# Reworking semaphore waits and step order in a fused GNN plus top-2 expert FFN kernel written in raw Bass

A Trainium2 kernel in raw Bass, reviewed for correctness before it was run.

## The reference

~~~python
import numpy as np
import jax
import jax.numpy as jnp
def _softmax(x, axis=-1):
    return jax.nn.softmax(x, axis=axis)
def _gelu(x):
    return jax.nn.gelu(x, approximate=True)
def _silu(x):
    return jax.nn.silu(x)
def _sigmoid(x):
    return jax.nn.sigmoid(x)
def _layernorm(x, axis=-1, eps=1e-05):
    m = jnp.mean(x, axis=axis, keepdims=True)
    v = jnp.var(x, axis=axis, keepdims=True)
    return (x - m) / jnp.sqrt(v + eps)
def _scatter_add(tgt, idx, src, axis=0):
    return tgt.at[idx].add(src)
def _segment_sum(src, seg, n):
    return jax.ops.segment_sum(src, seg, n)
kernel_name = 'mk_adj_ffn_d1_adj_r2_a2bb0b'
def setup_inputs(seed: int=0):
    np.random.seed(seed)
    _w = jnp.asarray
    def _rec_inputs():
        import jax
        import jax.numpy as jnp
        _gk = jax.random.key(seed)
        x = -0.0002928 + 1 * jax.random.normal(jax.random.fold_in(_gk, 1), (2048, 256), jnp.float32)
        _w = (1.0 + jnp.arange(2048, dtype=jnp.float32)) ** (-0.5)
        _w = _w / _w.mean()
        _pij = jnp.clip(0.00195312 * _w[:, None] * _w[None, :], 0.0, 1.0)
        _a = jax.random.uniform(jax.random.fold_in(_gk, 2), (2048, 2048)) < _pij
        _a = jnp.logical_or(_a, jnp.eye(2048, dtype=bool))
        _af = _a.astype(jnp.float32)
        _af = _af * jax.random.uniform(jax.random.fold_in(_gk, 3), (2048, 2048), jnp.float32, 0.05, 1)
        adj = _af
        return (x, adj)
    x, adj = _rec_inputs()
    def _L0_gnn_setup():
        import jax, jax.numpy as jnp
        import numpy as np
        N = 4096
        DIN = 256
        DOUT = 256
        key = jax.random.key(seed)
        k1, k2, k3 = jax.random.split(key, 3)
        x = jax.random.normal(k1, (N, DIN), dtype=jnp.float32)
        adj = jax.random.uniform(k2, (N, N), dtype=jnp.float32)
        W = jax.random.normal(k3, (DIN, DOUT), dtype=jnp.float32) * (1.0 / np.sqrt(DIN))
        b = jnp.zeros((DOUT,), dtype=jnp.float32)
        return {'x': x, 'adj': adj, 'W': W, 'b': b}
    _L0_gnn_all = _L0_gnn_setup()
    _L0_gnn_in = {k: v for k, v in _L0_gnn_all.items() if k in ('W', 'b')}
    del _L0_gnn_all
    def _L0_ffn_setup():
        import jax, jax.numpy as jnp
        import numpy as np
        TOP_K = 2
        key = jax.random.key(seed)
        ks = jax.random.split(key, 4)
        B, S, D, H, E = (2, 2048, 256, 1024, 8)
        scale_in = 1.0 / np.sqrt(D)
        scale_h = 1.0 / np.sqrt(H)
        return {'x': jax.random.normal(ks[0], (B, S, D), dtype=jnp.float32), 'gate_w': jax.random.normal(ks[1], (D, E), dtype=jnp.float32) * scale_in, 'gate_b': jnp.zeros((E,), dtype=jnp.float32), 'w1': jax.random.normal(ks[2], (E, D, H), dtype=jnp.float32) * scale_in, 'b1': jnp.zeros((E, H), dtype=jnp.float32), 'w2': jax.random.normal(ks[3], (E, H, D), dtype=jnp.float32) * scale_h, 'b2': jnp.zeros((E, D), dtype=jnp.float32)}
    _L0_ffn_all = _L0_ffn_setup()
    _L0_ffn_in = {k: v for k, v in _L0_ffn_all.items() if k in ('gate_w', 'gate_b', 'w1', 'b1', 'w2', 'b2')}
    del _L0_ffn_all
    return {'x': x, 'adj': adj, 'L0_gnn_W': _L0_gnn_in['W'], 'L0_gnn_b': _L0_gnn_in['b'], 'L0_ffn_gate_w': _L0_ffn_in['gate_w'], 'L0_ffn_gate_b': _L0_ffn_in['gate_b'], 'L0_ffn_w1': _L0_ffn_in['w1'], 'L0_ffn_b1': _L0_ffn_in['b1'], 'L0_ffn_w2': _L0_ffn_in['w2'], 'L0_ffn_b2': _L0_ffn_in['b2']}
def reference(x, adj, L0_gnn_W, L0_gnn_b, L0_ffn_gate_w, L0_ffn_gate_b, L0_ffn_w1, L0_ffn_b1, L0_ffn_w2, L0_ffn_b2):
    import jax
    import jax.numpy as jnp
    def _L0_gnn_ref(x, adj, W, b):
        import jax, jax.numpy as jnp
        import numpy as np
        N = 4096
        DIN = 256
        DOUT = 256
        rowsum = adj.sum(axis=1)
        d_inv_sqrt = jnp.where(rowsum > 0, rowsum ** (-0.5), 0.0)
        normalized_adj = d_inv_sqrt[:, None] * adj * d_inv_sqrt[None, :]
        support = normalized_adj @ x
        out = support @ W + b
        return jax.nn.relu(out)
    def _L0_ffn_ref(x, gate_w, gate_b, w1, b1, w2, b2):
        import jax, jax.numpy as jnp
        import numpy as np
        TOP_K = 2
        B, S, D = x.shape
        E = gate_w.shape[1]
        flat_x = x.reshape(-1, D)
        gate_logits = flat_x @ gate_w + gate_b
        raw_weights = jax.nn.softmax(gate_logits, axis=-1)
        top_w, top_idx = jax.lax.top_k(raw_weights, TOP_K)
        one_hot = jax.nn.one_hot(top_idx, E, dtype=flat_x.dtype)
        gate_output = (one_hot * top_w[..., None]).sum(axis=-2)
        h = jax.nn.gelu(jnp.einsum('td,edh->teh', flat_x, w1) + b1, approximate=False)
        expert_out = jnp.einsum('teh,ehd->ted', h, w2) + b2
        combined = jnp.einsum('ted,te->td', expert_out, gate_output)
        return combined.reshape(B, S, -1)
    x = x + _L0_gnn_ref(_layernorm(x, axis=-1), adj, L0_gnn_W, L0_gnn_b)
    x = x + _L0_ffn_ref(_layernorm(x, axis=-1)[None], L0_ffn_gate_w, L0_ffn_gate_b, L0_ffn_w1, L0_ffn_b1, L0_ffn_w2, L0_ffn_b2)[0]
    return x
_drawn_inputs = setup_inputs
def setup_inputs(seed=0):
    import zlib
    import numpy as np
    out = dict(_drawn_inputs(seed))
    spreads = {'L0_gnn_b': (0.0, 0.1),
     'L0_ffn_gate_b': (0.0, 0.1),
     'L0_ffn_b1': (0.0, 0.296),
     'L0_ffn_b2': (0.0, 0.1)}
    factors = {}
    for name, (base, spread) in spreads.items():
        noise = np.random.default_rng([zlib.crc32(name.encode()), seed]).standard_normal(out[name].shape)
        drawn = base * np.exp(spread * noise) if base else spread * noise
        out[name] = jnp.asarray(drawn.astype(out[name].dtype))
    for name, factor in factors.items():
        out[name] = (out[name] * factor).astype(out[name].dtype)
    return out
~~~

## The kernel before

This version deadlocked:

~~~text
DeadlockException: Deadlock detected!
simulate(): machine quiescent with 8 timeline(s) still parked — deadlock:
  core 0 I-1993: parked on SemWait { wait: SyncWait { sync_type: semaphore, id: 132, ant_name: Some("rowsum_ready"), wait_mode: sem_ge_imm, wait_value: Some(4), wait_reg: None }, receive_overhead_ns: 7 }
  core 0 I-1995: parked on DeviceAcquire { device: Engine { engine: DVE, component: WAIT_STAGE }, role: OTHER, parts: DeviceParts { mask: 65535, mode: 0 } }
  core 0 I-1997: parked on DeviceAcquire { device: Engine { engine: DVE, component: WAIT_STAGE }, role: OTHER, parts: DeviceParts { mask: 65535, mode: 0 } }
  core 0 I-1999: parked on DeviceAcquire { device: Engine { engine: DVE, component: WAIT_STAGE }, role: OTHER, parts: DeviceParts { mask: 65535, mode: 0 } }
  core 0 I-3927: parked on SemWait { wait: SyncWait { sync_type: semaphore, id: 125, ant_name: Some("xn_ready"), wait_mode: sem_ge_imm, wait_value: Some(5), wait_reg: None }, receive_overhead_ns: 12 }
  core 0 I-477: parked on SemWait { wait: SyncWait { sync_type: semaphore, id: 148, ant_name: Some("slot_ready"), wait_mode: sem_ge_imm, wait_value: Some(1), wait_reg: None }, receive_overhead_ns: 8 }
  core 0 I-717: parked on SemWait { wait: SyncWait { sync_type: semaphore, id: 126, ant_name: Some("xnT_psum"), wait_mode: sem_ge_imm, wait_value: Some(5), wait_reg: None }, receive_overhead_ns: 4 }
[cut]
~~~

~~~python
from contextlib import ExitStack
import concourse.bass as bass
from concourse import mybir
F32, F16, BF16 = mybir.dt.float32, mybir.dt.float16, mybir.dt.bfloat16
I32, U32 = mybir.dt.int32, mybir.dt.uint32
ACT, ALU, AX = mybir.ActivationFunctionType, mybir.AluOpType, mybir.AxisListType
P = 128
N, D, H, E, TOPK = 2048, 256, 1024, 8, 2
T = N // P
KD = D // P
HT = H // P
NT = TOPK * T + E - 1
REGION = N + P
EMPTY = E * REGION
ROW = D + E + 1
GATE0, IDCOL = D, D + E
EPS = 1e-5
XSCALE = 2.0 ** 11
EXPO_MASK = 0x7F800000
EXPO_UNIT = 1 << 23
TOP = 14
RB = 3
U = 4
LOOPS = NT // U
WCOLS = KD * H
def build(nc, t):
    ctx = ExitStack()
    with ctx:
        def sb(name, shape, dt=F32):
            return ctx.enter_context(nc.sbuf_tensor(name, shape, dt))
        def sem(name):
            return ctx.enter_context(nc.semaphore(name))
        arena = sb("arena", [P, T * N])
        x_all = sb("x_all", [P, T, D])
        Y = sb("Y", [P, T, D])
        stage = sb("stage", [P, 2, WCOLS])
        b2r = sb("b2r", [P, E, D])
        gnnb = sb("gnnb", [P, D])
        W = sb("W", [P, KD, D])
        gw = sb("gw", [P, KD, E])
        gb = sb("gb", [P, E])
        b1 = sb("b1", [P, E, HT])
        xn = sb("xn", [P, 2, D])
        xnT = sb("xnT", [P, 2, D])
        x1 = sb("x1", [P, 2, D])
        row = sb("row", [P, RB, ROW])
        red = sb("red", [P, 2, P])
        scratch = sb("scratch", [P, WCOLS // 2])
        pad = sb("pad", [P, ROW])
        identf = sb("identf", [P, P])
        identh = sb("identh", [P, P], F16)
        onesf = sb("onesf", [P, P])
        onesb = sb("onesb", [P, P], BF16)
        before = sb("before", [P, P], BF16)
        eps = sb("eps", [P, 1])
        zero = sb("zero", [P, 1])
        iota8 = sb("iota8", [P, E])
        eoff = sb("eoff", [P, E])
        tokid = sb("tokid", [P, T])
        iotat = sb("iotat", [P, NT])
        stats = sb("stats", [P, T, 6])
        mv = sb("mv", [P, T, 2])
        std = sb("std", [P, T])
        rstd = sb("rstd", [P, T])
        dmax = sb("dmax", [P, T])
        dsq = sb("dsq", [P, T])
        drec = sb("drec", [P, T])
        dinv = sb("dinv", [P, T])
        stats2 = sb("stats2", [P, 2, 6])
        mv2 = sb("mv2", [P, 2, 2])
        std2 = sb("std2", [P, 2, 1])
        rstd2 = sb("rstd2", [P, 2, 1])
        lg = sb("lg", [P, 2, E])
        top8 = sb("top8", [P, 2, E])
        idx8 = sb("idx8", [P, E], U32)
        idxf = sb("idxf", [P, 2])
        oh = sb("oh", [P, 2, TOPK, E])
        mask = sb("mask", [P, 2, E], BF16)
        cum = sb("cum", [P, T + 1, E], BF16)
        negm = sb("negm", [P, 2, 1])
        ex = sb("ex", [P, 2, E])
        sumex = sb("sumex", [P, 2, 1])
        rsum = sb("rsum", [P, 2, 1])
        base = sb("base", [P, E])
        tmp8 = sb("tmp8", [P, TOPK, E])
        slotf = sb("slotf", [P, TOPK])
        slot = sb("slot", [P, RB, TOPK], U32)
        ss = sb("ss", [P, E, 3])
        nsum = sb("nsum", [P, 3])
        ntmp = sb("ntmp", [P, 1])
        nroot = sb("nroot", [P, 3])
        nclip = sb("nclip", [P, 3])
        pw = sb("pw", [P, 3], I32)
        sc = sb("sc", [P, E, 3], I32)
        inv1 = sb("inv1", [P, E])
        inv2 = sb("inv2", [P, E])
        tl = sb("tl", [P, 6, E])
        tli = sb("tli", [P, 2, E], I32)
        etab = sb("etab", [1, NT], I32)
        rtab = sb("rtab", [1, NT], I32)
        ptab = sb("ptab", [1, E], I32)
        idu = sb("idu", [P, U, 1], U32)
        gs = sb("gs", [P, 2, 1])
        PS = ctx.enter_context(nc.psum_tensor("PS", [P, 8, 512], F32))
        arena_h = arena[:, :].bitcast(F16)
        wv = arena_h.rearrange("p (e q n) -> p e q n", e=E, q=4)
        junk = scratch[:, :].bitcast(BF16)
        cmp = scratch[0:1, 0:2 * E * NT].rearrange("p (q e t) -> p q e t", q=2, e=E)
        xflat = x_all[:, :, :].rearrange("p t d -> p (t d)")
        yflat = Y[:, :, :].rearrange("p t d -> p (t d)")
        g = xflat[:, 0:2 * H].rearrange("p (b n) -> p b n", b=2)
        hs = xflat[:, 2 * H:4 * H].bitcast(F16).rearrange("p (b q n) -> p b q n", b=2, q=2)
        xrow = yflat[:, 0:U * ROW].rearrange("p (b n) -> p b n", b=U)
        y0 = U * ROW
        xT = yflat[:, y0:y0 + 2 * D].bitcast(F16).rearrange("p (b n) -> p b n", b=2)
        yout = yflat[:, y0 + 2 * D:y0 + 4 * D].rearrange("p (b n) -> p b n", b=2)
        yb = yflat[:, y0 + 4 * D:y0 + 6 * D].rearrange("p (b n) -> p b n", b=2)
        lin = W[:, 0, :]
        tt = lin[0:1, 0:6 * NT].rearrange("p (q t) -> p q t", q=6)
        xs = nc.dram_tensor("xs", (EMPTY + P, ROW), F32).ap()
        out = t["out"]
        x_in, small_in = sem("x_in"), sem("small_in")
        adj_in = [sem(f"adj_in{i}") for i in range(T)]
        w_in = [sem("w1_in"), sem("w2_in")]
        const_chain, consts = sem("const_chain"), sem("consts")
        dve_chain = sem("dve_chain")
        var_ready, std_ready = sem("var_ready"), sem("std_ready")
        xn_ready, xnT_psum, xnT_ready = sem("xn_ready"), sem("xnT_psum"), sem("xnT_ready")
        Y_psum, Y_ready, Y_scaled = sem("Y_psum"), sem("Y_ready"), sem("Y_scaled")
        red_ready, rowsum_ready = sem("red_ready"), sem("rowsum_ready")
        deg_ready, deg_root = sem("deg_ready"), sem("deg_root")
        agg_ready, lin_done, x1_ready, x1_stored = (
            sem("agg_ready"), sem("lin_done"), sem("x1_ready"), sem("x1_stored"))
        var2_ready, std2_ready = sem("var2_ready"), sem("std2_ready")
        logits_psum, logits_read = sem("logits_psum"), sem("logits_read")
        cum_ready, rank_psum, rank_read = sem("cum_ready"), sem("rank_psum"), sem("rank_read")
        negm_ready, exp_ready = sem("negm_ready"), sem("exp_ready")
        slot_ready, scattered = sem("slot_ready"), sem("scattered")
        squares, norm_psum, norm_sum, norm_root = (
            sem("squares"), sem("norm_psum"), sem("norm_sum"), sem("norm_root"))
        scale_ready, hi_ready, lo_ready = sem("scale_ready"), sem("hi_ready"), sem("lo_ready")
        count_psum, tables, pads_in = sem("count_psum"), sem("tables"), sem("pads_in")
        xrow_in = [sem(f"xrow_in{j}") for j in range(U)]
        xT_psum, xT_ready = sem("xT_psum"), sem("xT_ready")
        h_psum, g_ready, h_hi, h_split = sem("h_psum"), sem("g_ready"), sem("h_hi"), sem("h_split")
        y_psum, yb_ready, gs_ready, y_ready = (
            sem("y_psum"), sem("yb_ready"), sem("gs_ready"), sem("y_ready"))
        added = sem("added")
        pool_step = sem("pool_step")
        act_step, dve_step = sem("act_step"), sem("dve_step")
        block = ctx.enter_context(nc.Block())
        def tiles(body):
            def run(eng):
                for j in range(U):
                    body(0, j)
                with eng.Fori(1, LOOPS) as u:
                    for j in range(U):
                        body(u, j)
                for j in range(NT - U * LOOPS):
                    body(LOOPS, j)
            return run
        def later(u, j, n):
            u, j = u + (j + n) // U, (j + n) % U
            if isinstance(u, int) and U * u + j >= NT:
                return None
            return u, j
        @block.sync
        def _(sp):
            sp.dma_start(x_all[:, :, :], t["x"]).then_inc(x_in, 16)
            for i in range(T):
                sp.dma_start(arena[:, i * N:(i + 1) * N], t["adjT"][i]).then_inc(adj_in[i], 16)
            sp.wait_ge(consts, 1)
            sp.dma_start(xs[EMPTY:EMPTY + P, :], pad[:, :]).then_inc(pads_in, 16)
            sp.dma_start(out[N:N + P, :], pad[:, 0:D]).then_inc(x1_stored, 16)
            def load_expert(e):
                if e:
                    sp.wait_ge(lo_ready, 2 * e)
                sp.dma_start(stage[:, 0, :], t["w1"][e]).then_inc(w_in[0], 16)
                sp.dma_start(stage[:, 1, :], t["w2"][e]).then_inc(w_in[1], 16)
            load_expert(0)
            for i in range(T):
                sp.wait_ge(x1_ready, i + 1)
                sp.dma_start(out[i * P:(i + 1) * P, :], x1[:, i % 2, :]).then_inc(x1_stored, 16)
                if i % 2 and i // 2 + 1 < E:
                    load_expert(i // 2 + 1)
            sp.wait_ge(tables, 1)
            for e in range(E):
                r = sp.value_load(ptab[0:1, e:e + 1], min_val=0, max_val=EMPTY - P)
                sp.dma_start(xs[bass.ds(r, P), :], pad[:, :]).then_inc(pads_in, 16)
            sp.wait_ge(pads_in, 16 * (E + 1))
            sp.wait_ge(scattered, 16 * TOPK * T)
            sp.wait_ge(agg_ready, T)
            def load_rows(u, j):
                if not (isinstance(u, int) and u == 0):
                    sp.wait_ge(added, (u - 1) * U * 16 + (j + 1) * 16)
                r = sp.value_load(rtab[0:1, bass.ds(u * U + j, 1)], min_val=0, max_val=EMPTY)
                sp.dma_start(xrow[:, j, :], xs[bass.ds(r, P), :]).then_inc(xrow_in[j], 16)
            tiles(load_rows)(sp)
        @block.gpsimd
        def _(pool):
            n = [0]
            def link(ins):
                n[0] += 1
                ins.then_inc(const_chain, 1)
                pool.wait_ge(const_chain, n[0])
            pool.memset(identf[:, :], 0.0)
            pool.memset(identh[:, :], 0.0)
            pool.memset(onesf[:, :], 1.0)
            pool.memset(onesb[:, :], 1.0)
            pool.memset(before[:, :], 0.0)
            pool.memset(eps[:, :], EPS)
            pool.memset(zero[:, :], 0.0)
            pool.memset(cum[:, 0, :], 0.0)
            link(pool.memset(pad[:, :], 0.0))
            for m in (identf, identh):
                pool.affine_select(out=m[:, :], in_=m[:, :], compare_op=ALU.not_equal, fill=1.0,
                                   base=0, pattern=[[-1, P]], channel_multiplier=1)
            pool.affine_select(out=before[:, :], in_=before[:, :], compare_op=ALU.is_ge, fill=1.0,
                               base=0, pattern=[[-1, P]], channel_multiplier=1)
            def iota(o, pattern, b, m):
                return pool.iota(o, pattern=pattern, base=b, channel_multiplier=m,
                                 allow_small_or_imprecise_dtypes=True)
            iota(iota8[:, :], [[1, E]], 0, 0)
            iota(eoff[:, :], [[REGION, E]], 0, 0)
            iota(tokid[:, :], [[P, T]], 0, 1)
            iota(iotat[:, :], [[1, NT]], 0, 0)
            iota(pad[:, IDCOL:IDCOL + 1], [[0, 1]], N, 1).then_inc(consts, 1)
            for i in range(T):
                pool.wait_ge(slot_ready, i + 1)
                for k in range(TOPK):
                    pool.indirect_dma_start(
                        xs[:, :], bass.IndirectOffsetOnAxis(ap=slot[:, i % RB, k:k + 1], axis=0),
                        row[:, i % RB, :], None).then_inc(scattered, 16)
            pool.wait_ge(x1_stored, 16 * (T + 1))
            def add_rows(u, j):
                first = isinstance(u, int) and u == 0 and j == 0
                if not first:
                    pool.wait_ge(added, (u * U + j) * 16)
                    pool.sem_inc(pool_step, 1)
                pool.wait_ge(y_ready, u * U + j + 1)
                pool.sem_inc(pool_step, 1)
                pool.indirect_dma_start(
                    out[:, :], bass.IndirectOffsetOnAxis(ap=idu[:, j, :], axis=0),
                    yout[:, j % 2, :], None, compute_op=ALU.add).then_inc(added, 16)
            tiles(add_rows)(pool)
            pool.wait_ge(added, 16 * NT)
        @block.scalar
        def _(act):
            for dst, src in ((W, "W"), (gw, "gate_w"), (b1, "b1"), (b2r, "b2")):
                act.dma_start(dst[:, :, :], t[src]).then_inc(small_in, 16)
            for dst, src in ((gb, "gate_b"), (gnnb, "gnn_b")):
                act.dma_start(dst[:, :], t[src]).then_inc(small_in, 16)
            act.wait_ge(var_ready, 1)
            act.wait_ge(consts, 1)
            act.activation(std[:, :], mv[:, :, 1], ACT.Sqrt, bias=eps[:, :]).then_inc(std_ready, 1)
            def copy_xnT(n):
                act.wait_ge(xnT_psum, n + 1)
                if n >= 2:
                    if n - 2 < T:
                        act.wait_ge(Y_psum, n - 1)
                    else:
                        act.wait_ge(logits_psum, n - T - 1)
                act.activation(xnT[:, n % 2, :], PS[:, 2 + n % 2, 0:D], ACT.Copy)\
                   .then_inc(xnT_ready, 1)
            def copy_Y(i):
                act.wait_ge(Y_psum, i + 1)
                act.activation(Y[:, i, :], PS[:, i % 2, 0:D], ACT.Copy).then_inc(Y_ready, 1)
            def deg(q):
                act.wait_ge(deg_ready, q + 1)
                act.activation(dsq[:, 4 * q:4 * q + 4], dmax[:, 4 * q:4 * q + 4], ACT.Sqrt)\
                   .then_inc(deg_root, 1)
            for i in range(T + 1):
                if i < T:
                    copy_xnT(i)
                if i:
                    copy_Y(i - 1)
            for q in range(4):
                deg(q)
            def square_sums(e):
                if e == 0:
                    act.wait_ge(small_in, 16 * 6)
                for q in range(2):
                    act.wait_ge(w_in[q], 16 * (e + 1))
                    act.activation(junk, stage[:, q, :], ACT.Square,
                                   accum_out=ss[:, e, q:q + 1])
                act.activation(junk[:, 0:HT], b1[:, e, :], ACT.Square,
                               accum_out=ss[:, e, 2:3]).then_inc(squares, 1)
            def norm_roots(e):
                act.wait_ge(norm_sum, e + 1)
                act.activation(nroot[:, :], nsum[:, :], ACT.Sqrt).then_inc(norm_root, 1)
            def hi_parts(e):
                act.wait_ge(scale_ready, e + 1)
                act.wait_ge(agg_ready, 2 * e + 2)
                for q in range(2):
                    act.activation(wv[:, e, 2 * q, :], stage[:, q, :], ACT.Copy,
                                   scale=sc[:, e, q:q + 1].bitcast(F32)).then_inc(hi_ready, 1)
            for i in range(T + 2):
                if i < T:
                    act.wait_ge(var2_ready, i + 1)
                    act.activation(std2[:, i % 2, :], mv2[:, i % 2, 1:2], ACT.Sqrt,
                                   bias=eps[:, :]).then_inc(std2_ready, 1)
                if 1 <= i <= T:
                    copy_xnT(T + i - 1)
                if i % 2 == 0 and i // 2 < E:
                    square_sums(i // 2)
                    norm_roots(i // 2)
                if 1 <= i <= T:
                    act.wait_ge(negm_ready, i)
                    act.activation(ex[:, (i - 1) % 2, :], lg[:, (i - 1) % 2, :], ACT.Exp,
                                   bias=negm[:, (i - 1) % 2, :],
                                   accum_out=sumex[:, (i - 1) % 2, :]).then_inc(exp_ready, 1)
                if i % 2 and i // 2 < E:
                    hi_parts(i // 2)
            def copy_xT(u, j):
                act.wait_ge(xT_psum, u * U + j + 1)
                act.sem_inc(act_step, 1)
                if not (isinstance(u, int) and u * U + j < 2):
                    act.wait_ge(h_psum, 2 * (u * U + j) - 2)
                    act.sem_inc(act_step, 1)
                act.activation(xT[:, j % 2, :], PS[:, 6 + j % 2, 0:D].bitcast(F16), ACT.Copy)\
                   .then_inc(xT_ready, 1)
            def gelus(u, j):
                e = act.value_load(etab[0:1, bass.ds(u * U + j, 1)], min_val=0, max_val=E - 1)
                for q in range(2):
                    act.wait_ge(h_psum, 2 * (u * U + j) + q + 1)
                    act.sem_inc(act_step, 1)
                    if q == 0 and not (isinstance(u, int) and u * U + j < 2):
                        act.wait_ge(h_split, 2 * (u * U + j) - 2)
                        act.sem_inc(act_step, 1)
                    for h in range(q * HT // 2, (q + 1) * HT // 2):
                        last = act.activation(
                            g[:, j % 2, h * P:(h + 1) * P],
                            PS[:, 2 * (j % 2) + q, (h % (HT // 2)) * P:(h % (HT // 2) + 1) * P],
                            ACT.Gelu,
                            bias=b1[:, bass.ds(e, 1), h:h + 1].rearrange("p a b -> p (a b)"),
                            scale=inv1[:, bass.ds(e, 1)])
                    last.then_inc(g_ready, 1)
            act.wait_ge(tables, 1)
            copy_xT(0, 0)
            copy_xT(0, 1)
            gelus(0, 0)
            def body(u, j):
                if nxt := later(u, j, 1):
                    gelus(*nxt)
                if nxt := later(u, j, 2):
                    copy_xT(*nxt)
            tiles(body)(act)
        @block.vector
        def _(dve):
            n = [0]
            def link(ins):
                n[0] += 1
                ins.then_inc(dve_chain, 1)
                dve.wait_ge(dve_chain, n[0])
            dve.wait_ge(x_in, 16)
            for i in range(T):
                last = dve.bn_stats(stats[:, i, :], x_all[:, i, :])
            link(last)
            for i in range(T):
                last = dve.bn_aggr(mv[:, i, :], stats[:, i, :])
            last.then_inc(var_ready, 1)
            dve.wait_ge(std_ready, 1)
            link(dve.reciprocal(rstd[:, :], std[:, :]))
            for i in range(T):
                if i >= 2:
                    dve.wait_ge(xnT_psum, i - 1)
                dve.tensor_scalar(xn[:, i % 2, :], x_all[:, i, :], mv[:, i, 0:1], rstd[:, i:i + 1],
                                  ALU.subtract, ALU.mult).then_inc(xn_ready, 1)
                dve.wait_ge(adj_in[i], 16)
                if i >= 2:
                    dve.wait_ge(rowsum_ready, i - 1)
                dve.tensor_reduce(red[:, i % 2, :],
                                  arena[:, i * N:(i + 1) * N].rearrange("p (k c) -> p c k", k=T),
                                  AX.X, ALU.add).then_inc(red_ready, 1)
                if i % 4 == 3:
                    c = slice(i - 3, i + 1)
                    dve.wait_ge(rowsum_ready, i + 1)
                    dve.tensor_scalar(dmax[:, c], PS[:, 6, c], 2.0 ** -116, None, ALU.max)\
                       .then_inc(deg_ready, 1)
                    dve.wait_ge(deg_root, i // 4 + 1)
                    link(dve.reciprocal(drec[:, c], dsq[:, c]))
                    link(dve.scalar_tensor_tensor(dinv[:, c], PS[:, 6, c], 0.0, drec[:, c],
                                                  ALU.is_gt, ALU.mult))
                    dve.wait_ge(Y_ready, i + 1)
                    for k in range(i - 3, i + 1):
                        dve.tensor_scalar(Y[:, k, :], Y[:, k, :], dinv[:, k:k + 1], None,
                                          ALU.mult).then_inc(Y_scaled, 1)
            dve.wait_ge(small_in, 16 * 6)
            def new_x(i):
                b = i % 2
                dve.wait_ge(agg_ready, i + 1)
                dve.scalar_tensor_tensor(lin[:, :], PS[:, b, 0:D], dinv[:, i:i + 1], gnnb[:, :],
                                         ALU.mult, ALU.add).then_inc(lin_done, 1)
                dve.wait_ge(lin_done, i + 1)
                if i >= 2:
                    dve.wait_ge(x1_stored, 16 * i)
                dve.scalar_tensor_tensor(x1[:, b, :], lin[:, :], 0.0, x_all[:, i, :],
                                         ALU.max, ALU.add).then_inc(x1_ready, 1)
                dve.wait_ge(x1_ready, i + 1)
                link(dve.bn_stats(stats2[:, b, :], x1[:, b, :]))
                dve.bn_aggr(mv2[:, b, :], stats2[:, b, :]).then_inc(var2_ready, 1)
            def normalise(i):
                b = i % 2
                dve.wait_ge(std2_ready, i + 1)
                link(dve.reciprocal(rstd2[:, b, :], std2[:, b, :]))
                dve.wait_ge(xnT_psum, T + i - 1)
                dve.tensor_scalar(xn[:, b, :], x1[:, b, :], mv2[:, b, 0:1], rstd2[:, b, :],
                                  ALU.subtract, ALU.mult).then_inc(xn_ready, 1)
                dve.wait_ge(xn_ready, T + i + 1)
                if i >= RB:
                    dve.wait_ge(scattered, 16 * TOPK * (i - RB + 1))
                words = row[:, i % RB, 0:D].bitcast(F16)
                link(dve.tensor_scalar(words[:, 0:D], xn[:, b, :], XSCALE, None, ALU.mult))
                dve.scalar_tensor_tensor(words[:, D:2 * D], xn[:, b, :], XSCALE, words[:, 0:D],
                                         ALU.mult, ALU.subtract)
                dve.tensor_copy(row[:, i % RB, IDCOL:IDCOL + 1], tokid[:, i:i + 1])
            def choose(i):
                b = i % 2
                dve.wait_ge(logits_psum, i + 1)
                dve.tensor_tensor(lg[:, b, :], PS[:, 4, 0:E], gb[:, :], ALU.add)\
                   .then_inc(logits_read, 1)
                dve.wait_ge(logits_read, i + 1)
                link(dve.max(top8[:, b, :], lg[:, b, :]))
                dve.tensor_scalar(negm[:, b, :], top8[:, b, 0:1], -1.0, None, ALU.mult)\
                   .then_inc(negm_ready, 1)
                link(dve.max_index(idx8[:, :], top8[:, b, :], lg[:, b, :]))
                link(dve.tensor_copy(idxf[:, :], idx8[:, 0:TOPK]))
                for k in range(TOPK):
                    last = dve.tensor_scalar(oh[:, b, k, :], iota8[:, :], idxf[:, k:k + 1], None,
                                             ALU.is_equal)
                link(last)
                link(dve.tensor_tensor(mask[:, b, :], oh[:, b, 0, :], oh[:, b, 1, :], ALU.add))
                dve.tensor_tensor(cum[:, i + 1, :], cum[:, i, :], mask[:, b, :], ALU.add)\
                   .then_inc(cum_ready, 1)
            def gates(i):
                b = i % 2
                dve.wait_ge(exp_ready, i + 1)
                link(dve.reciprocal(rsum[:, b, :], sumex[:, b, :]))
                link(dve.scalar_tensor_tensor(row[:, i % RB, GATE0:GATE0 + E], ex[:, b, :],
                                              rsum[:, b, :], mask[:, b, :], ALU.mult, ALU.mult))
            def slots(i):
                b = i % 2
                dve.wait_ge(rank_psum, i + 1)
                dve.tensor_tensor(base[:, :], PS[:, 5, 0:E], eoff[:, :], ALU.add)\
                   .then_inc(rank_read, 1)
                dve.wait_ge(rank_read, i + 1)
                for k in range(TOPK):
                    last = dve.tensor_tensor_reduce(tmp8[:, k, :], oh[:, b, k, :], base[:, :],
                                                    1.0, 0.0, ALU.mult, ALU.add, slotf[:, k:k + 1])
                link(last)
                if i >= RB:
                    dve.wait_ge(scattered, 16 * TOPK * (i - RB + 1))
                dve.tensor_copy(slot[:, i % RB, :], slotf[:, :]).then_inc(slot_ready, 1)
            def scales(e):
                dve.wait_ge(norm_psum, e + 1)
                link(dve.tensor_scalar(ntmp[:, :], PS[:, 7, 2:3], 2.0, None, ALU.mult))
                dve.tensor_copy(nsum[:, 0:2], PS[:, 7, 0:2])
                dve.scalar_tensor_tensor(nsum[:, 2:3], PS[:, 7, 0:1], 2.0 * D, ntmp[:, :],
                                         ALU.mult, ALU.add).then_inc(norm_sum, 1)
                dve.wait_ge(norm_root, e + 1)
                link(dve.tensor_scalar(nclip[:, :], nroot[:, :], 2.0 ** -60, None, ALU.max))
                link(dve.tensor_scalar(pw[:, :], nclip[:, :].bitcast(I32), EXPO_MASK, None,
                                       ALU.bitwise_and))
                pf = pw[:, :].bitcast(F32)
                dve.tensor_scalar(inv1[:, e:e + 1], pf[:, 0:1], 2.0 ** -TOP / XSCALE, None,
                                  ALU.mult)
                dve.scalar_tensor_tensor(inv2[:, e:e + 1], pf[:, 1:2], 2.0 ** (-2 * TOP),
                                         pf[:, 2:3], ALU.mult, ALU.mult)
                dve.tensor_scalar(sc[:, e, :], pw[:, :], -1.0, float((254 + TOP) * EXPO_UNIT),
                                  ALU.mult, ALU.add).then_inc(scale_ready, 1)
            def lo_parts(e):
                for q in range(2):
                    dve.wait_ge(hi_ready, 2 * e + q + 1)
                    dve.scalar_tensor_tensor(wv[:, e, 2 * q + 1, :], stage[:, q, :],
                                             sc[:, e, q:q + 1].bitcast(F32), wv[:, e, 2 * q, :],
                                             ALU.mult, ALU.subtract).then_inc(lo_ready, 1)
            for i in range(T + 2):
                if i < T:
                    new_x(i)
                if 1 <= i <= T:
                    choose(i - 1)
                if i < T:
                    normalise(i)
                if i >= 2:
                    slots(i - 2)
                if i % 2 == 0 and i // 2 < E:
                    scales(i // 2)
                if 1 <= i <= T:
                    gates(i - 1)
                if i % 2 and i // 2 < E:
                    lo_parts(i // 2)
            dve.wait_ge(count_psum, 1)
            cnt = PS[:, 7, 8:8 + E]
            dve.tensor_scalar(tli[:, 0, :], cnt, float(P - 1), None, ALU.add)
            link(dve.tensor_tensor(ptab[0:1, :], PS[0:1, 7, 8:8 + E], eoff[0:1, :], ALU.add))
            link(dve.tensor_scalar(tli[:, 1, :], tli[:, 0, :], P.bit_length() - 1, None,
                                   ALU.logical_shift_right))
            link(dve.tensor_copy(tl[:, 0, :], tli[:, 1, :]))
            link(dve.tensor_tensor_scan(tl[:, 1, :], onesf[:, 0:E], tl[:, 0, :], 0.0,
                                        ALU.mult, ALU.add))
            for e in range(E):
                dve.tensor_scalar(cmp[:, 0, e, :], iotat[0:1, :], tl[0:1, 1, e:e + 1], None,
                                  ALU.is_ge)
                last = dve.tensor_scalar(cmp[:, 1, e, :], iotat[0:1, :], tl[0:1, 1, e:e + 1],
                                         tl[0:1, 0, e:e + 1], ALU.is_ge, ALU.mult)
            link(last)
            for q in range(2):
                last = dve.tensor_reduce(tt[:, q, :], cmp[:, q, :, :].rearrange("p e t -> p t e"),
                                         AX.X, ALU.add)
            link(last)
            link(dve.tensor_tensor(tt[:, 2, :], iotat[0:1, :], tt[:, 1, :], ALU.subtract))
            link(dve.tensor_scalar(tt[:, 3, :], tt[:, 2, :], float(P), None, ALU.mult))
            link(dve.scalar_tensor_tensor(tt[:, 4, :], tt[:, 0, :], float(REGION), tt[:, 3, :],
                                          ALU.mult, ALU.add))
            dve.tensor_scalar(etab[:, :], tt[:, 0, :], float(E - 1), None, ALU.min)
            dve.tensor_scalar(rtab[:, :], tt[:, 4, :], float(EMPTY), None, ALU.min)\
               .then_inc(tables, 1)
            def split(u, j):
                e = dve.value_load(etab[0:1, bass.ds(u * U + j, 1)], min_val=0, max_val=E - 1)
                s = sc[:, :, :].bitcast(F32)[:, bass.ds(e, 1), 2:3].rearrange("p a b -> p (a b)")
                half = H // 2
                for q in range(2):
                    cols = slice(q * half, (q + 1) * half)
                    dve.wait_ge(g_ready, 2 * (u * U + j) + q + 1)
                    dve.sem_inc(dve_step, 1)
                    if q == 0 and not (isinstance(u, int) and u * U + j < 2):
                        dve.wait_ge(y_psum, u * U + j - 1)
                        dve.sem_inc(dve_step, 1)
                    dve.tensor_scalar(hs[:, j % 2, 0, cols], g[:, j % 2, cols], s, None,
                                      ALU.mult).then_inc(h_hi, 1)
                    dve.wait_ge(h_hi, 2 * (u * U + j) + q + 1)
                    dve.sem_inc(dve_step, 1)
                    dve.scalar_tensor_tensor(hs[:, j % 2, 1, cols], g[:, j % 2, cols], s,
                                             hs[:, j % 2, 0, cols], ALU.mult, ALU.subtract)\
                       .then_inc(h_split, 1)
            def result(u, j):
                tau = u * U + j
                e = dve.value_load(etab[0:1, bass.ds(tau, 1)], min_val=0, max_val=E - 1)
                gate = xrow[:, j, GATE0:GATE0 + E][:, bass.ds(e, 1)]
                dve.wait_ge(xrow_in[j], (u + 1) * 16)
                dve.sem_inc(dve_step, 1)
                if not (isinstance(u, int) and tau < 2):
                    dve.wait_ge(added, (tau - 1) * 16)
                    dve.sem_inc(dve_step, 1)
                dve.tensor_copy(idu[:, j, :], xrow[:, j, IDCOL:IDCOL + 1])
                dve.tensor_tensor(gs[:, j % 2, :], gate, inv2[:, bass.ds(e, 1)], ALU.mult)\
                   .then_inc(gs_ready, 1)
                dve.tensor_scalar(yb[:, j % 2, :],
                                  b2r[:, bass.ds(e, 1), :].rearrange("p a b -> p (a b)"),
                                  gate, None, ALU.mult).then_inc(yb_ready, 1)
                dve.wait_ge(gs_ready, tau + 1)
                dve.sem_inc(dve_step, 1)
                dve.wait_ge(yb_ready, tau + 1)
                dve.sem_inc(dve_step, 1)
                dve.wait_ge(y_psum, tau + 1)
                dve.sem_inc(dve_step, 1)
                dve.scalar_tensor_tensor(yout[:, j % 2, :], PS[:, 4 + j % 2, 0:D], gs[:, j % 2, :],
                                         yb[:, j % 2, :], ALU.mult, ALU.add).then_inc(y_ready, 1)
            split(0, 0)
            def body(u, j):
                if nxt := later(u, j, 1):
                    split(*nxt)
                result(u, j)
            tiles(body)(dve)
        @block.tensor
        def _(pe):
            def transposes(n):
                pe.wait_ge(xn_ready, n + 1)
                if n >= 2:
                    pe.wait_ge(xnT_ready, n - 1)
                for k in range(KD):
                    last = pe.transpose(PS[:, 2 + n % 2, k * P:(k + 1) * P],
                                        xn[:, n % 2, k * P:(k + 1) * P], identf[:, :])
                last.then_inc(xnT_psum, 1)
            def product_W(i):
                pe.wait_ge(xnT_ready, i + 1)
                if i >= 2:
                    pe.wait_ge(Y_ready, i - 1)
                for k in range(KD):
                    last = pe.matmul(PS[:, i % 2, 0:D], xnT[:, i % 2, k * P:(k + 1) * P],
                                     W[:, k, :], start=(k == 0), stop=(k == KD - 1))
                last.then_inc(Y_psum, 1)
            def rowsum(i):
                pe.wait_ge(red_ready, i + 1)
                pe.matmul(PS[:, 6, i:i + 1], red[:, i % 2, :], onesf[:, 0:1], start=True,
                          stop=True).then_inc(rowsum_ready, 1)
            pe.wait_ge(consts, 1)
            pe.wait_ge(small_in, 16 * 6)
            for i in range(T + 1):
                if i < T:
                    transposes(i)
                if i:
                    product_W(i - 1)
                    rowsum(i - 1)
            def adj_product(i, ks):
                if ks[0] == 0:
                    if i >= 2:
                        pe.wait_ge(lin_done, i - 1)
                    if i == 0:
                        pe.wait_ge(Y_ready, T)
                for k in ks:
                    if i == 0:
                        pe.wait_ge(Y_scaled, k + 1)
                    c = i * N + k * P
                    last = pe.matmul(PS[:, i % 2, 0:D], arena[:, c:c + P], Y[:, k, :],
                                     start=(k == 0), stop=(k == T - 1))
                if ks[-1] == T - 1:
                    last.then_inc(agg_ready, 1)
            def logits(i):
                pe.wait_ge(xnT_ready, T + i + 1)
                if i:
                    pe.wait_ge(logits_read, i)
                for k in range(KD):
                    last = pe.matmul(PS[:, 4, 0:E], xnT[:, i % 2, k * P:(k + 1) * P], gw[:, k, :],
                                     start=(k == 0), stop=(k == KD - 1))
                last.then_inc(logits_psum, 1)
            def ranks(i):
                pe.wait_ge(cum_ready, i + 1)
                if i:
                    pe.wait_ge(rank_read, i)
                pe.matmul(PS[:, 5, 0:E], before[:, :], mask[:, i % 2, :], start=True, stop=False)
                pe.matmul(PS[:, 5, 0:E], onesb[:, :], cum[:, i, :], start=False, stop=True)\
                  .then_inc(rank_psum, 1)
            def norms(e):
                pe.wait_ge(squares, e + 1)
                if e:
                    pe.wait_ge(norm_sum, e)
                pe.matmul(PS[:, 7, 0:3], onesf[:, :], ss[:, e, :], start=True, stop=True)\
                  .then_inc(norm_psum, 1)
            for i in range(T + 2):
                if i < T:
                    adj_product(i, range(T // 2))
                if 1 <= i <= T:
                    transposes(T + i - 1)
                if i >= 2:
                    ranks(i - 2)
                if i < T:
                    adj_product(i, range(T // 2, T))
                if i % 2 == 0 and i // 2 < E:
                    norms(i // 2)
                if 1 <= i <= T:
                    logits(i - 1)
            pe.matmul(PS[:, 7, 8:8 + E], onesb[:, :], cum[:, T, :], start=True, stop=True)\
              .then_inc(count_psum, 1)
            pe.wait_ge(rank_read, T)
            pe.wait_ge(lo_ready, 2 * E)
            def expert(u, j):
                return pe.value_load(etab[0:1, bass.ds(u * U + j, 1)], min_val=0, max_val=E - 1)
            def weights(e, q, c, n):
                return wv[:, bass.ds(e, 1), q, c:c + n].rearrange("p a b -> p (a b)")
            def turn_rows(u, j):
                pe.wait_ge(xrow_in[j], (u + 1) * 16)
                if not (isinstance(u, int) and u * U + j < 2):
                    pe.wait_ge(xT_ready, u * U + j - 1)
                words = xrow[:, j, 0:D].bitcast(F16)
                for k in range(2 * KD):
                    last = pe.transpose(PS[:, 6 + j % 2, 0:D].bitcast(F16)[:, k * P:(k + 1) * P],
                                        words[:, k * P:(k + 1) * P], identh[:, :])
                last.then_inc(xT_psum, 1)
            def up(u, j):
                e = expert(u, j)
                pe.wait_ge(xT_ready, u * U + j + 1)
                if not (isinstance(u, int) and u * U + j < 2):
                    pe.wait_ge(g_ready, 2 * (u * U + j) - 2)
                for h in range(HT):
                    o = PS[:, 2 * (j % 2) + h // 4, (h % 4) * P:(h % 4 + 1) * P]
                    for k in range(KD):
                        c = k * H + h * P
                        x_hi = xT[:, j % 2, k * P:(k + 1) * P]
                        x_lo = xT[:, j % 2, (KD + k) * P:(KD + k + 1) * P]
                        pe.matmul(o, weights(e, 0, c, P), x_hi, start=(k == 0), stop=False)
                        pe.matmul(o, weights(e, 0, c, P), x_lo, start=False, stop=False)
                        last = pe.matmul(o, weights(e, 1, c, P), x_hi, start=False,
                                         stop=(k == KD - 1))
                    if h % 4 == 3:
                        last.then_inc(h_psum, 1)
            def down(u, j):
                e = expert(u, j)
                if not (isinstance(u, int) and u * U + j < 2):
                    pe.wait_ge(y_ready, u * U + j - 1)
                o = PS[:, 4 + j % 2, 0:D]
                for h in range(HT):
                    if h % 4 == 0:
                        pe.wait_ge(h_split, 2 * (u * U + j) + h // 4 + 1)
                    h_hi_, h_lo_ = (hs[:, j % 2, q, h * P:(h + 1) * P] for q in range(2))
                    pe.matmul(o, h_hi_, weights(e, 2, h * D, D), start=(h == 0), stop=False)
                    pe.matmul(o, h_hi_, weights(e, 3, h * D, D), start=False, stop=False)
                    last = pe.matmul(o, h_lo_, weights(e, 2, h * D, D), start=False,
                                     stop=(h == HT - 1))
                last.then_inc(y_psum, 1)
            pe.wait_ge(tables, 1)
            turn_rows(0, 0)
            turn_rows(0, 1)
            up(0, 0)
            def body(u, j):
                if nxt := later(u, j, 1):
                    up(*nxt)
                if nxt := later(u, j, 2):
                    turn_rows(*nxt)
                down(u, j)
            tiles(body)(pe)
def kernel(**inputs):
    import numpy as np
    import concourse.bacc as bacc
    from concourse.bass_utils import run_bass_kernel_spmd
    def rows(a, p=P):
        return np.broadcast_to(np.asarray(a).reshape(1, -1), (p, np.asarray(a).size))
    i = {k: np.asarray(v) for k, v in inputs.items()}
    arrays = {
        "x": i["x"].reshape(T, P, D).transpose(1, 0, 2),
        "adjT": i["adj"].reshape(T, P, T, P).transpose(0, 3, 2, 1).reshape(T, P, N),
        "W": i["L0_gnn_W"].reshape(KD, P, D).transpose(1, 0, 2),
        "gnn_b": rows(i["L0_gnn_b"]),
        "gate_w": i["L0_ffn_gate_w"].reshape(KD, P, E).transpose(1, 0, 2),
        "gate_b": rows(i["L0_ffn_gate_b"]),
        "w1": i["L0_ffn_w1"].reshape(E, KD, P, H).transpose(0, 2, 1, 3).reshape(E, P, WCOLS),
        "b1": i["L0_ffn_b1"].reshape(E, HT, P).transpose(2, 0, 1),
        "w2": i["L0_ffn_w2"].reshape(E, HT, P, D).transpose(0, 2, 1, 3).reshape(E, P, WCOLS),
        "b2": rows(i["L0_ffn_b2"]).reshape(P, E, D),
    }
    arrays = {f"{k}_in": np.ascontiguousarray(v) for k, v in arrays.items()}
    nc = bacc.Bacc("TRN2", target_bir_lowering=False, num_devices=1)
    t = {k[:-3]: nc.dram_tensor(k, v.shape, F32, kind="ExternalInput").ap()
         for k, v in arrays.items()}
    t["out"] = nc.dram_tensor("y_out", (N + P, D), F32, kind="ExternalOutput").ap()
    build(nc, t)
    r = run_bass_kernel_spmd(nc, [arrays], core_ids=[0])
    return r.results[0]["y_out"][:N]
~~~

## The change

The kernel normalises the tokens, aggregates them over a degree-scaled adjacency, routes each token to two of eight experts through DRAM row buckets, and adds the expert results back with accumulating DMAs. This revision moves the degree steps of the Vector and Scalar engines to one tile after the group they close, so the Tensor engine can reach the row sums they wait for. It also gives the `x1` stores one semaphore per buffer, counts the pad-row store in `pads_in`, chains the writes to `junk` through `squares`, and makes the Vector engine wait for its own tables before it loads from them.

~~~diff
--- before.py
+++ after.py
@@ -129,9 +129,9 @@
         Y_psum, Y_ready, Y_scaled = sem("Y_psum"), sem("Y_ready"), sem("Y_scaled")
         red_ready, rowsum_ready = sem("red_ready"), sem("rowsum_ready")
         deg_ready, deg_root = sem("deg_ready"), sem("deg_root")
         agg_ready, lin_done, x1_ready, x1_stored = (
-            sem("agg_ready"), sem("lin_done"), sem("x1_ready"), sem("x1_stored"))
+            sem("agg_ready"), sem("lin_done"), sem("x1_ready"), [sem("x1_stored0"), sem("x1_stored1")])
         var2_ready, std2_ready = sem("var2_ready"), sem("std2_ready")
         logits_psum, logits_read = sem("logits_psum"), sem("logits_read")
         cum_ready, rank_psum, rank_read = sem("cum_ready"), sem("rank_psum"), sem("rank_read")
         negm_ready, exp_ready = sem("negm_ready"), sem("exp_ready")
@@ -170,25 +170,26 @@
             for i in range(T):
                 sp.dma_start(arena[:, i * N:(i + 1) * N], t["adjT"][i]).then_inc(adj_in[i], 16)
             sp.wait_ge(consts, 1)
             sp.dma_start(xs[EMPTY:EMPTY + P, :], pad[:, :]).then_inc(pads_in, 16)
-            sp.dma_start(out[N:N + P, :], pad[:, 0:D]).then_inc(x1_stored, 16)
+            sp.dma_start(out[N:N + P, :], pad[:, 0:D]).then_inc(pads_in, 16)
             def load_expert(e):
                 if e:
                     sp.wait_ge(lo_ready, 2 * e)
                 sp.dma_start(stage[:, 0, :], t["w1"][e]).then_inc(w_in[0], 16)
                 sp.dma_start(stage[:, 1, :], t["w2"][e]).then_inc(w_in[1], 16)
             load_expert(0)
             for i in range(T):
                 sp.wait_ge(x1_ready, i + 1)
-                sp.dma_start(out[i * P:(i + 1) * P, :], x1[:, i % 2, :]).then_inc(x1_stored, 16)
+                sp.dma_start(out[i * P:(i + 1) * P, :], x1[:, i % 2, :])\
+                  .then_inc(x1_stored[i % 2], 16)
                 if i % 2 and i // 2 + 1 < E:
                     load_expert(i // 2 + 1)
             sp.wait_ge(tables, 1)
             for e in range(E):
                 r = sp.value_load(ptab[0:1, e:e + 1], min_val=0, max_val=EMPTY - P)
                 sp.dma_start(xs[bass.ds(r, P), :], pad[:, :]).then_inc(pads_in, 16)
-            sp.wait_ge(pads_in, 16 * (E + 1))
+            sp.wait_ge(pads_in, 16 * (E + 2))
             sp.wait_ge(scattered, 16 * TOPK * T)
             sp.wait_ge(agg_ready, T)
             def load_rows(u, j):
                 if not (isinstance(u, int) and u == 0):
@@ -230,9 +231,11 @@
                 for k in range(TOPK):
                     pool.indirect_dma_start(
                         xs[:, :], bass.IndirectOffsetOnAxis(ap=slot[:, i % RB, k:k + 1], axis=0),
                         row[:, i % RB, :], None).then_inc(scattered, 16)
-            pool.wait_ge(x1_stored, 16 * (T + 1))
+            for b in range(2):
+                pool.wait_ge(x1_stored[b], 16 * T // 2)
+            pool.wait_ge(pads_in, 16 * (E + 2))
             def add_rows(u, j):
                 first = isinstance(u, int) and u == 0 and j == 0
                 if not first:
                     pool.wait_ge(added, (u * U + j) * 16)
@@ -273,17 +276,20 @@
                 if i < T:
                     copy_xnT(i)
                 if i:
                     copy_Y(i - 1)
-            for q in range(4):
-                deg(q)
+                if i and i % 4 == 0:
+                    deg(i // 4 - 1)
             def square_sums(e):
                 if e == 0:
                     act.wait_ge(small_in, 16 * 6)
                 for q in range(2):
                     act.wait_ge(w_in[q], 16 * (e + 1))
+                    if e or q:
+                        act.wait_ge(squares, 3 * e + q)
                     act.activation(junk, stage[:, q, :], ACT.Square,
-                                   accum_out=ss[:, e, q:q + 1])
+                                   accum_out=ss[:, e, q:q + 1]).then_inc(squares, 1)
+                act.wait_ge(squares, 3 * e + 2)
                 act.activation(junk[:, 0:HT], b1[:, e, :], ACT.Square,
                                accum_out=ss[:, e, 2:3]).then_inc(squares, 1)
             def norm_roots(e):
                 act.wait_ge(norm_sum, e + 1)
@@ -360,41 +366,46 @@
                 last = dve.bn_aggr(mv[:, i, :], stats[:, i, :])
             last.then_inc(var_ready, 1)
             dve.wait_ge(std_ready, 1)
             link(dve.reciprocal(rstd[:, :], std[:, :]))
-            for i in range(T):
-                if i >= 2:
-                    dve.wait_ge(xnT_psum, i - 1)
-                dve.tensor_scalar(xn[:, i % 2, :], x_all[:, i, :], mv[:, i, 0:1], rstd[:, i:i + 1],
-                                  ALU.subtract, ALU.mult).then_inc(xn_ready, 1)
-                dve.wait_ge(adj_in[i], 16)
-                if i >= 2:
-                    dve.wait_ge(rowsum_ready, i - 1)
-                dve.tensor_reduce(red[:, i % 2, :],
-                                  arena[:, i * N:(i + 1) * N].rearrange("p (k c) -> p c k", k=T),
-                                  AX.X, ALU.add).then_inc(red_ready, 1)
-                if i % 4 == 3:
-                    c = slice(i - 3, i + 1)
-                    dve.wait_ge(rowsum_ready, i + 1)
-                    dve.tensor_scalar(dmax[:, c], PS[:, 6, c], 2.0 ** -116, None, ALU.max)\
-                       .then_inc(deg_ready, 1)
-                    dve.wait_ge(deg_root, i // 4 + 1)
-                    link(dve.reciprocal(drec[:, c], dsq[:, c]))
-                    link(dve.scalar_tensor_tensor(dinv[:, c], PS[:, 6, c], 0.0, drec[:, c],
-                                                  ALU.is_gt, ALU.mult))
-                    dve.wait_ge(Y_ready, i + 1)
-                    for k in range(i - 3, i + 1):
-                        dve.tensor_scalar(Y[:, k, :], Y[:, k, :], dinv[:, k:k + 1], None,
-                                          ALU.mult).then_inc(Y_scaled, 1)
+            def degrees(q):
+                c = slice(4 * q, 4 * q + 4)
+                dve.wait_ge(rowsum_ready, 4 * q + 4)
+                dve.tensor_scalar(dmax[:, c], PS[:, 6, c], 2.0 ** -116, None, ALU.max)\
+                   .then_inc(deg_ready, 1)
+                dve.wait_ge(deg_root, q + 1)
+                link(dve.reciprocal(drec[:, c], dsq[:, c]))
+                link(dve.scalar_tensor_tensor(dinv[:, c], PS[:, 6, c], 0.0, drec[:, c],
+                                              ALU.is_gt, ALU.mult))
+                dve.wait_ge(Y_ready, 4 * q + 4)
+                for k in range(4 * q, 4 * q + 4):
+                    dve.tensor_scalar(Y[:, k, :], Y[:, k, :], dinv[:, k:k + 1], None,
+                                      ALU.mult).then_inc(Y_scaled, 1)
+            for i in range(T + 1):
+                if i < T:
+                    if i >= 2:
+                        dve.wait_ge(xnT_psum, i - 1)
+                    dve.tensor_scalar(xn[:, i % 2, :], x_all[:, i, :], mv[:, i, 0:1],
+                                      rstd[:, i:i + 1], ALU.subtract, ALU.mult)\
+                       .then_inc(xn_ready, 1)
+                    dve.wait_ge(adj_in[i], 16)
+                    if i >= 2:
+                        dve.wait_ge(rowsum_ready, i - 1)
+                    dve.tensor_reduce(
+                        red[:, i % 2, :],
+                        arena[:, i * N:(i + 1) * N].rearrange("p (k c) -> p c k", k=T),
+                        AX.X, ALU.add).then_inc(red_ready, 1)
+                if i and i % 4 == 0:
+                    degrees(i // 4 - 1)
             dve.wait_ge(small_in, 16 * 6)
             def new_x(i):
                 b = i % 2
                 dve.wait_ge(agg_ready, i + 1)
                 dve.scalar_tensor_tensor(lin[:, :], PS[:, b, 0:D], dinv[:, i:i + 1], gnnb[:, :],
                                          ALU.mult, ALU.add).then_inc(lin_done, 1)
                 dve.wait_ge(lin_done, i + 1)
                 if i >= 2:
-                    dve.wait_ge(x1_stored, 16 * i)
+                    dve.wait_ge(x1_stored[b], 16 * (i // 2))
                 dve.scalar_tensor_tensor(x1[:, b, :], lin[:, :], 0.0, x_all[:, i, :],
                                          ALU.max, ALU.add).then_inc(x1_ready, 1)
                 dve.wait_ge(x1_ready, i + 1)
                 link(dve.bn_stats(stats2[:, b, :], x1[:, b, :]))
@@ -514,8 +525,9 @@
                                           ALU.mult, ALU.add))
             dve.tensor_scalar(etab[:, :], tt[:, 0, :], float(E - 1), None, ALU.min)
             dve.tensor_scalar(rtab[:, :], tt[:, 4, :], float(EMPTY), None, ALU.min)\
                .then_inc(tables, 1)
+            dve.wait_ge(tables, 1)
             def split(u, j):
                 e = dve.value_load(etab[0:1, bass.ds(u * U + j, 1)], min_val=0, max_val=E - 1)
                 s = sc[:, :, :].bitcast(F32)[:, bass.ds(e, 1), 2:3].rearrange("p a b -> p (a b)")
                 half = H // 2
@@ -621,9 +633,9 @@
                 pe.matmul(PS[:, 5, 0:E], before[:, :], mask[:, i % 2, :], start=True, stop=False)
                 pe.matmul(PS[:, 5, 0:E], onesb[:, :], cum[:, i, :], start=False, stop=True)\
                   .then_inc(rank_psum, 1)
             def norms(e):
-                pe.wait_ge(squares, e + 1)
+                pe.wait_ge(squares, 3 * e + 3)
                 if e:
                     pe.wait_ge(norm_sum, e)
                 pe.matmul(PS[:, 7, 0:3], onesf[:, :], ss[:, e, :], start=True, stop=True)\
                   .then_inc(norm_psum, 1)
~~~

## The check

The check is the build for the chip, then a run in the instruction-level simulator with its race detector on. The run must end, and the outputs must be finite and agree with the reference within bounds. The ways it can end:

A. it passes
B. a data race: two accesses to the same memory (SBUF, PSUM or DRAM) that nothing orders, a PSUM bank conflict among them
C. a semaphore race: a wait that different increments can meet, or an increment or clear that is not ordered with a wait and can change what the wait sees
D. deadlock or hang: instructions wait on each other for ever, whether the build finds the cycle, the simulator stops, or the run times out
E. NaN or inf turns up in an output or on the way
F. wrong values: finite, but they differ from the reference by more than the check allows
G. a read of memory that was never written or still holds another tile's data, or an access out of bounds
H. the build refuses the kernel: no space, an operand or instruction that the hardware rules do not allow, or a check of the builder such as low-precision accumulation
I. the chip stops the program with an error

## The review, before the run

**Degree step, the old deadlock.** At DVE trip 4, `xn(4)` and `red(4)` are issued before `degrees(0)` waits for `rowsum_ready` 4.
- PE trip 4 runs `transposes(4)` (`xn_ready` 5, now met), `product_W(3)`, then `rowsum(3)`.
- ACT trip 4 runs `copy_xnT(4)`, `copy_Y(3)`, then `deg(0)`, so `Y_ready` 4 and `deg_root` 1 both arrive.
- The last group runs at i=16 on both engines. No cycle remains.

**PSUM bank 6.** DVE reads it in `degrees(q)` while PE could write the next row sum. `rowsum(4q+4)` follows `transposes(4q+5)`, which needs an `xn` issued only after the linked `dinv`. Reads and writes are ordered.

**`x1_stored[b]`.** Tile i waits for `16 * (i // 2)`, which is exactly the earlier stores of its parity. Store i cannot be issued before `x1_ready` i+1, so one store per semaphore is in flight. Pool waits for 128 on each, equal to 8 stores of 16. `pads_in` gets E+2 = 10 DMAs, and both waiters ask for 160.

**`squares`.** There are three increments per expert. The waits are 3e, 3e+1 and 3e+2 on ACT, and 3e+3 in `norms`. All agree.

**`scattered`.** Up to two DMAs per tile share it. At `normalise(i)` only tiles 0..i-3 can have been issued, because `slots(i-2)` comes later on DVE. The wait of 32(i-2) is therefore all of them. The waits in `slots` never exceed what DVE has already seen (384 and 416 at the end, against 416).

**Phase 2 cycle hunt.**
- PE trip i needs `normalise(i-1)`, `choose(i-2)` and `new_x(i-2)` from earlier DVE trips.
- `norms` needs squares from ACT trip i, which need `new_x(i)`, the stage load and, for the `copy_xnT` ahead of them, PE's `transposes` of the same trip, issued before `norms`.
- `load_expert(e)` waits for `lo_parts(e-1)` at DVE trip 2e-1. The stores DVE needs by then were issued ahead of it.
- ACT takes `norm_roots` before Exp, and DVE takes `scales` before `gates`, so the orders match.

**Phase 3.** NT=39: four tiles unrolled, eight loop trips of four, three tail tiles. `later` stops at 39.
- `added` has one DMA in flight, since Pool waits for `(u * U + j) * 16` first.
- `xrow[j]` is reloaded only after the add of its last tile, and `idu[j]` is rewritten only after that reload.
- `g`, `hs`, `xT`, `yout` and PSUM banks 0–7 alternate by parity. Their waits (`h_split` 2τ-2, `y_psum` τ-1, `h_psum` 2τ-2, `added` 16(τ-1), `g_ready` 2τ-2, `y_ready` τ-1) each cover tile τ-2.
- `turn_rows(τ+2)` needs the add of τ-2 and `copy_xT(τ)` and nothing later, so there is no cycle.

**Overlays.** `wv` for expert e covers adjacency tiles 2e and 2e+1, and ACT waits for `agg_ready` 2e+2. `xrow` over `Y` waits for `agg_ready` T. `g` over `x_all` waits for `tables`. `cmp` over `junk` is ordered through `squares`, `norm_psum` and DVE. `lin` over `W` is ordered by `agg_ready`.

**Tables.** `dve.wait_ge(tables, 1)` closes the read of `etab` by DVE's own `value_load`. SP, ACT and PE already waited. DVE gets `consts` through ACT's `std_ready`.

**Reads of unwritten memory.** Pads cover count..count+127, so each 128-row load is fully written. The largest pad start, 17280, equals `EMPTY - P`.

**Numerics.** xn·2048 is at most about 32,700 and fits fp16. Finite fp16 pairs viewed as fp32 cannot be NaN. The scale exponents cancel in `inv1` and `inv2`. Counts in `cum` are at most 16 and exact in bf16. A near tie for second place could flip a route, but that is unlikely.

**Build.** The change adds one semaphore and no SBUF. The earlier version already built.

**Least trust.** The writes to `xs`. Scatters, the EMPTY-block store and `xs[bass.ds(r, P), :]` are not all ordered against each other. They are safe only because their rows are disjoint at run time; a detector that takes an indirect DMA as touching the whole tensor would object. Phases 2 and 3 also lie beyond where the previous run stopped.

Chances: A 64, B 13, C 7, D 4, E 2, F 6, G 2, H 1, I 1.

Forecast: A.

## The result

The version passed the check.

## Why

The earlier run settles the first fault.
- In the old code DVE trip 3 issued `xn(3)` and `red(3)`, then waited for `rowsum_ready` at 4. `xn(4)` came after that wait.
- On PE, trip 4 holds `transposes(4)`, then `product_W(3)`, then `rowsum(3)`, which makes the fourth increment.
- `transposes(4)` waits for `xn_ready` at 5, and only `xn(4)` raises it that far. DVE waited for PE, and PE for DVE.

The tool text shows both ends: one wait for `rowsum_ready` at 4 and one for `xn_ready` at 5.

Now `degrees(0)` runs in DVE trip 4, behind `xn(4)` and `red(4)`. PE trip 4 can finish, and `rowsum(3)` arrives.

The ACT half was needed too. `deg` used to follow the whole loop. With only DVE moved, DVE would wait in trip 4 for `deg_root` at 1. ACT would stand at `copy_xnT(5)`, waiting for `xnT_psum` at 6, which needs `xn(5)` from DVE trip 5. That is a second cycle (not run). `if i and i % 4 == 0:` puts `deg(0)` after `copy_Y(3)` in the same ACT trip. The bound `range(T + 1)` gives the last group its place at 16.

**Bank 6.** `rowsum(4)` stands behind `transposes(5)`, whose `xn(5)` is issued after `degrees(0)` has read `PS[:, 6, c]`. PE therefore cannot write the bank during that read.

**`x1_stored`.** The old semaphore took the pad store and the stores of both buffers. For tile 2 the wait was 32, which the pad store and store 1 could meet without store 0, so `x1[:, 0, :]` could be overwritten in flight. The new wait, `x1_stored[b]` at `16 * (i // 2)`, counts only earlier stores of the same buffer. The next store needs an `x1_ready` that comes after it, so each semaphore has one store in flight. The totals are 8 × 16 = 128 for each semaphore, and 2 + 8 DMAs make the 160 asked of `pads_in`.

**`squares`.** The three Square steps of an expert all write `junk`. Each now waits for every earlier one: 3e, 3e + 1, 3e + 2. `norms` waits for `3 * e + 3`. Had it kept `e + 1`, expert 0's matmul could have started after one of three columns of `ss`.

**Tables.** `dve.wait_ge(tables, 1)` stands between DVE's own writes of `etab` and its `value_load`. Issue order alone would not show that the table had landed.

**Expert loop.** Each wait covers tile τ−2 of its double buffer. `added` has one accumulate in flight, because Pool waits for `(u * U + j) * 16` before it issues the next. A tile holds rows of one expert, so a token appears in it once, and pad ids differ by row. No accumulate names a row twice.

**Numerics.** A normalised row of 256 has entries of at most about 16, and 16 × 2048 fits fp16. The power-of-two scales are undone by `inv1` and `inv2`.

**Not settled.** The old run stopped at the deadlock, so no run shows which of the other edits the check would have demanded. The pass does not show whether the detector compares the disjoint writes to `xs` by row, or how near any routing tie came.

## On a chip

The pass does not show the order in which DMAs land on a chip. The two scatters of a tile share `scattered`, and by the code each wait on it asks for all that can have been issued or, in `slots`, for a count that an earlier Vector wait has already seen, which agrees with the Trainium skill's DMA page, where only a full count means that the data has landed. No chip run is shown, so timing and the accuracy of the chip's Gelu and Exp tables against the bounds stay open.

## The review in hindsight

The forecast was right. The deciding step was to lay trip 4 of PE, ACT and DVE side by side and find each awaited increment ahead of any wait that depended on it. The same hunt was then carried into the second phase, which the old run never reached: `load_expert(e)` against `lo_parts(e-1)`, `norm_roots` before Exp, `scales` before `gates`.

The count for `scattered` was also done well. At `normalise(i)` only tiles up to i − 3 can have been issued, so 32(i − 2) is all of them, and the shared semaphore is harmless there.

The review says that no cycle remains, but not that the old order of ACT held a second one, behind the cycle in the tool text. A reader would gain from seeing that moving DVE alone would still have hung.

The place given least trust, the writes to `xs` that only their row numbers keep apart, drew no objection. The 13 put on B was a fair doubt, since nothing shown says how the detector treats an indirect store.

## What to carry to other kernels

When a wait is moved to break a deadlock, write out the same trip of every engine involved and check each increment the wait needs; a second cycle can stand behind the first. A run that stops at a deadlock has not run the code after it, so later phases need the same counting. Where stores from two buffers share a DMA semaphore, ask whether the newer store can meet the wait meant for the older; one semaphore per buffer takes away that case, and it is still to be checked that each semaphore has one store in flight.
